# A change to a kernel

A Trainium2 kernel in raw Bass. Each change is traced through the code before it is run; then its result is given, and at the end why.

## The inputs

From the reference program:

~~~python
kernel_name = 'mk_metaformer_d1_conv_nchw256_r2_3d605d'
~~~

The reference program's inputs, by name, type and shape:

~~~text
x: float32 [16, 128, 32, 32]
L0_conv_m1_Win: float32 [2048, 1024]
L0_conv_m1_convw: float32 [1024, 1, 4]
L0_conv_m1_convb: float32 [1024]
L0_conv_m1_Wx: float32 [68, 1024]
L0_conv_m1_Wdt: float32 [1024, 64]
L0_conv_m1_bdt: float32 [1024]
L0_conv_m1_Alog: float32 [1024, 2]
L0_conv_m1_D: float32 [1024]
L0_conv_m1_Wout: float32 [1024, 1024]
L0_conv_m2_Win: float32 [2048, 1024]
L0_conv_m2_convw: float32 [1024, 1, 4]
L0_conv_m2_convb: float32 [1024]
L0_conv_m2_Wx: float32 [68, 1024]
L0_conv_m2_Wdt: float32 [1024, 64]
L0_conv_m2_bdt: float32 [1024]
L0_conv_m2_Alog: float32 [1024, 2]
L0_conv_m2_D: float32 [1024]
L0_conv_m2_Wout: float32 [1024, 1024]
L0_conv_ln1_g: float32 [1024]
L0_conv_ln1_b: float32 [1024]
L0_conv_ln2_g: float32 [1024]
L0_conv_ln2_b: float32 [1024]
L0_conv_W_mid: float32 [128, 128]
L0_conv_W_spa: float32 [1024, 1024]
L0_conv_b_spa: float32 [1024]
L0_conv_W_res: float32 [128, 128]
L0_ffn_W_gat: float32 [128, 16]
L0_ffn_att_src: float32 [4, 4]
L0_ffn_att_dst: float32 [4, 4]
L0_ffn_b_gat: float32 [16]
L0_ffn_ln_gamma: float32 [16]
L0_ffn_ln_beta: float32 [16]
L0_ffn_W1: float32 [4, 128, 256]
L0_ffn_b1: float32 [4, 256]
L0_ffn_W2: float32 [4, 256, 128]
L0_ffn_b2: float32 [4, 128]
L0_ffn_edge_index: int32 [2, 524288]
~~~

## The kernel

This version passes the check below. Parts that the changes do not touch are left out, as marked.

~~~python
from contextlib import ExitStack
import concourse.bass as bass
from concourse import mybir
ALU = mybir.AluOpType
ACT = mybir.ActivationFunctionType
AX = mybir.AxisListType
F32 = mybir.dt.float32
BF16 = mybir.dt.bfloat16
I32 = mybir.dt.int32
P = 128
B, C, S = 16, 128, 1024
NT = B * C
KC = S // P
DTR, NST, DCONV = 64, 2, 4
XD = DTR + 2 * NST
QW = 512
NQ = NT // QW
HALF = S // QW
M = B * S
NE = 524288
BINS = M // P
HEADS, EXP = 4, 4
CH = 8
QC = 4
QF = CH * QC
QUADS = NE // (P * QF)
EC = 4
CE = EC * P
CHUNKS = NE // CE + BINS + 8
SLOTS = CHUNKS * CE
SRC_BITS = 15
NO_NODE = M
EMPTY = (P << SRC_BITS) | NO_NODE
FAR = float(1 << 20)
BIG = 1e30
ROW = 32
FH = 2
D2 = 256
# ... lines 39 to 45 stand in the diff
        self.eng, self.sem, self.base, self.n = eng, sem, base, 0
    def mark(self, ins):
        self.n += 1
        ins.then_inc(self.sem, 1)
        return self.n
    def wait(self, mark):
        self.eng.wait_ge(self.sem, self.base + mark)
    def __call__(self, ins, wait_apart=None):
        self.n += 1
        ins.then_inc(self.sem, 1)
        if wait_apart:
            wait_apart(self.eng, (self.sem, self.base + self.n))
        else:
            self.eng.wait_ge(self.sem, self.base + self.n)
    def end(self, per):
        assert self.n == per, (self.n, per)
def program(nc, a, stop=99):
    ctx = ExitStack()
    scr = a["scratch"]
    def sem(name):
        return ctx.enter_context(nc.semaphore(name))
    with ctx:
        def sb(name, shape, dt, where=None):
            return (where or ctx).enter_context(nc.sbuf_tensor(name, shape, dt))
        def ps(name, shape, dt, where=None):
            return (where or ctx).enter_context(nc.psum_tensor(name, shape, dt))
        slots_d, counts_d, r_d, sz_d, tab_d = (scr[k] for k in ("slots", "counts", "r", "sz", "tab"))
        s_passed = sem("s_passed")
        def wait_apart(eng, *waits):
            for sem_, n in waits:
                eng.wait_ge(sem_, n)
            eng.sem_inc(s_passed, 1)
        ident = sb("ident", [P, P], F32)
        ident_b = sb("ident_b", [P, P], BF16)
        iota_b = sb("iota_b", [P, P], BF16)
        ones = sb("ones", [P, P], F32)
        inv_c = sb("inv_c", [P, P], F32)
        eps5 = sb("eps5", [P, 1], F32)
        eps6 = sb("eps6", [P, 1], F32)
        s_const = sem("s_const")
        s_dst = sem("s_dst")
        s_split = sem("s_split")
        s_hot = [sem("s_hot0"), sem("s_hot1")]
        s_hist = [sem("s_hist0"), sem("s_hist1")]
        s_histall = sem("s_histall")
        s_fill = sem("s_fill")
        s_ck = sem("s_ck")
        s_sv = sem("s_sv")
        s_sp = sem("s_sp")
        s_cnt = sem("s_cnt")
        s_cd = sem("s_cd")
        xT = sb("xT", [P, KC, NT], F32)
        act = sb("act", [P, KC, NT], F32)
        x2 = xT[:].rearrange("p k n -> p (k n)")
        tokens = act[:].rearrange("p k n -> p (k n)")
        estack = ctx.enter_context(ExitStack())
        upper = sb("upper", [P, P], BF16, estack)
        lower = sb("lower", [P, P], BF16, estack)
        hot = sb("hot", [P, QC, CH, P], BF16, estack)
        q_bin = sb("q_bin", [P, QF], I32, estack)
        q_binf = sb("q_binf", [P, QF], F32, estack)
        q_far = sb("q_far", [P, QF], F32, estack)
        q_lo = sb("q_lo", [P, QF], I32, estack)
        q_wrap = sb("q_wrap", [P, QF], F32, estack)
        q_srcf = sb("q_srcf", [P, QF], F32, estack)
        q_src = sb("q_src", [P, QF], I32, estack)
        q_pack = sb("q_pack", [P, QF], I32, estack)
        rank_f = sb("rank_f", [P, CH], F32, estack)
        prod = sb("prod", [P, CH, P], BF16, estack)
        slot_i = sb("slot_i", [P, QC, CH], I32, estack)
        pack_i = sb("pack_i", [P, QC, CH], I32, estack)
        bstack = ctx.enter_context(ExitStack())
        base_row = sb("base_row", [1, CH * P], F32, bstack)
        with ExitStack() as st:
            chunk_bin = sb("chunk_bin", [1, CHUNKS + 1], I32, st)
            NCOL = QUADS * QF
            dst = tokens[:, 0:NCOL].bitcast(I32).rearrange("p (q f) -> p q f", f=QF)
            tmp_i = tokens[:, NCOL:2 * NCOL].bitcast(I32)
            hi_a = x2[:, 0:NCOL].bitcast(BF16)[:, 0:NCOL]
            hi_b = x2[:, NCOL:2 * NCOL].bitcast(BF16)[:, 0:NCOL]
            hot_a = sb("hot_a", [P, 2, CH, 4, QC * 8], BF16, st)
# ... lines 127 to 152 left out
            with nc.Block() as block:
                @block.sync
                def _(sp):
                    sp.dma_start(dst, a["edges"][1].rearrange("(q p f) -> p q f", p=P, f=QF)).then_inc(s_dst, 16)
# ... lines 157 to 206 left out
                def _(v):
# ... lines 208 to 219 left out
                    with v.Fori(0, GROUPS // 2) as g:
                        for x in range(2):
# ... lines 222 to 224 left out
                            for q in range(4):
                                v.tensor_tensor(hot_a[:, x, :, q, :].rearrange("p c (f a) -> p c f a", a=8),
                                                fa[:, q * QF:(q + 1) * QF].rearrange("p (c f) -> p c f", f=QC)
                                                .unsqueeze(3).to_broadcast([P, CH, QC, 8]),
                                                iota_b[:, 0:8].unsqueeze(1).unsqueeze(1)
                                                .to_broadcast([P, CH, QC, 8]), ALU.is_equal)
# ... lines 231 to 298 left out
        s_scat = [sem(f"s_scat{n}") for n in range(QC)]
        s_eck = sem("s_eck")
        EDGE_CK = 4
        edge_src = a["edges"][0].rearrange("(q p f) -> q p f", p=P, f=QF)
        edge_dst = a["edges"][1].rearrange("(q p f) -> q p f", p=P, f=QF)
        loads = [0]
        def edges_buffer(name, n, st):
            loads[0] += 1
            return sb("raw_" + name, [P, 2, n, QF], I32, st), loads[0]
        def edges_load(sp, raw, first, n):
            for i, edges in enumerate((edge_src, edge_dst)):
                sp.dma_start(raw[:, i, 0:n, :], edges[first:first + n].rearrange("q p f -> p q f")).then_inc(s_raw, 16)
        def edges_split(v, k, src, dst_):
# ... lines 312 to 316 left out
            ck(v.tensor_tensor(q_srcf[:], src, q_wrap[:], ALU.add))
            v.tensor_scalar(q_far[:], q_binf[:], float(BINS), FAR, ALU.is_ge, ALU.mult)
            ck(v.tensor_scalar(q_src[:], q_srcf[:], float(M - 1), 0.0, ALU.min, ALU.max))
            ck(v.tensor_tensor(q_pack[:], q_src[:], q_lo[:], ALU.bitwise_or))
            ck.end(EDGE_CK)
        def edges_hot(v, t):
            v.tensor_tensor(hot[:, t], iota_b[:].unsqueeze(1).to_broadcast([P, CH, P]),
                            q_binf[:].rearrange("p (c t) -> p t c", t=QC)[:, t, :].unsqueeze(2)
                            .to_broadcast([P, CH, P]), ALU.is_equal).then_inc(s_eh, 1)
        def edges_vector(v, k, t, raw=None, at=None):
            v.wait_ge(s_slot, QC * k + t)
            for x in range(2):
                v.wait_ge(s_rank[x], QC * k + t + 1)
                for c in range(4):
                    last = v.tensor_tensor_reduce(prod[:, 4 * x + c], hot[:, t, 4 * x + c, :],
                                                  rank_ps[:, x, c, :], 1.0, 0.0, ALU.mult, ALU.add,
                                                  rank_f[:, 4 * x + c:4 * x + c + 1])
                last.then_inc(s_ttr[x], 1)
            if t + 1 < QC:
                edges_hot(v, t + 1)
            v.wait_ge(s_ttr[0], QC * k + t + 1)
            v.wait_ge(s_ttr[1], QC * k + t + 1)
            v.wait_ge(s_scat[t], 16 * CH * k)
            v.tensor_copy(pack_i[:, t, :], q_pack[:].rearrange("p (c t) -> p t c", t=QC)[:, t, :])
            v.tensor_tensor(slot_i[:, t, :], rank_f[:],
                            q_far[:].rearrange("p (c t) -> p t c", t=QC)[:, t, :],
                            ALU.add).then_inc(s_slot, 1)
            if t == QC - 1 and raw is not None:
                tile, load = raw
                v.wait_ge(s_raw, 32 * load)
                v.wait_ge(s_slot, QC * k + QC)
                edges_split(v, k + 1, *(tile[:, i, bass.ds(at, 1), :].rearrange("p o f -> p (o f)") for i in range(2)))
                edges_hot(v, 0)
        def edges_tensor(t_, k, t):
            t_.wait_ge(s_eh, QC * k + t + 1)
            for x in range(2):
                t_.wait_ge(s_ttr[x], QC * k + t)
                t_.matmul(rank_ps[:, x], lower[:], hot[:, (t - 1) % QC, 4 * x:4 * x + 4, :],
                          start=False, stop=True, skip_group_check=True)
                t_.matmul(rank_ps[:, x], upper[:], hot[:, t, 4 * x:4 * x + 4, :],
                          start=False, stop=True, skip_group_check=True).then_inc(s_rank[x], 1)
        def edges_gpsimd(g, first, n):
            with g.Fori(first, first + n) as k:
                for t in range(QC):
                    wait_apart(g, (s_slot, QC * k + t + 1))
                    for c in range(CH):
                        g.indirect_dma_start(slots_d[:, :], bass.IndirectOffsetOnAxis(ap=slot_i[:, t, c:c + 1], axis=0),
                                             pack_i[:, t, c:c + 1], None, bounds_check=SLOTS - 1,
                                             oob_is_err=False).then_inc(s_scat[t], 16)
        s_base = sem("s_base")
        with ExitStack() as st, nc.Block() as block:
            raw, load = edges_buffer("first", 1, st)
            @block.tensor
            def _(t):
                for x in range(2):
                    last = t.matmul(rank_ps[:, x], ones[0:1, :], base_row[:, x * QW:(x + 1) * QW],
                                    start=True, stop=True)
                last.then_inc(s_base, 1)
                t.wait_ge(s_base, 1)
            @block.sync
            def _(sp):
                edges_load(sp, raw, 0, 1)
            @block.vector
            def _(v):
                v.wait_ge(s_raw, 32)
                edges_split(v, 0, raw[:, 0, 0, :], raw[:, 1, 0, :])
                edges_hot(v, 0)
        bstack.close()
        mstack = ctx.enter_context(ExitStack())
        conv_ps = ps("conv_ps", [P, 6, QW], F32, mstack)
        big = sb("big", [P, 4, NT], F32, mstack)
        x_in = a["x"].rearrange("b c h w -> b c (h w)")
        s_px = sem("s_px")
        s_pw = sem("s_pw")
        s_pv = sem("s_pv")
        s_pa = sem("s_pa")
        s_pp = sem("s_pp")
        s_pr = sem("s_pr")
        with ExitStack() as st, nc.Block() as block:
            xin = sb("xin", [P, S], F32, st)
# ... lines 397 to 415 stand in the diff
                with sp.Fori(0, B) as b:
                    sp.wait_ge(s_pv, NV * b)
                    sp.dma_start(xin[:], x_in[bass.ds(b, 1)].rearrange("o c s -> (o c) s")).then_inc(s_px, 16)
                    sp.wait_ge(s_pa, NA * b + 6)
                    sp.dma_start(r_d[bass.ds(b, 1)].rearrange("o c s -> (o c) s"), r2[:]).then_inc(s_pr, 16)
                sp.wait_ge(s_pr, 16 * B)
            @block.vector
            def _(v):
                with v.Fori(0, B) as b:
                    v.wait_ge(s_px, 16 * b + 16)
# ... lines 426 to 438 stand in the diff
                    s.wait_ge(s_pv, NV * b + 1)
                    s.activation(sq[:], xc[:], ACT.Square).then_inc(s_pa, 1)
                    s.wait_ge(s_pp, NP * b + 2)
                    s.wait_ge(s_pa, NA * b + 1)
                    s.activation(sq[:], flat(pb), ACT.Sqrt, bias=eps6[:, 0:1]).then_inc(s_pa, 1)
                    s.wait_ge(s_pp, NP * b + 3)
                    s.activation(xs[:], flat(pc).rearrange("p (k n) -> p k n", k=KC), ACT.Copy).then_inc(s_pa, 1)
                    s.activation(xT[:, :, bass.ds(b * P, P)], flat(pc).rearrange("p (k n) -> p k n", k=KC),
                                 ACT.Copy).then_inc(s_pa, 1)
                    s.wait_ge(s_pp, NP * b + 4)
                    s.activation(r1[:], flat(pa), ACT.Silu).then_inc(s_pa, 1)
                    s.wait_ge(s_pp, NP * b + 5)
                    s.wait_ge(s_pr, 16 * b)
                    s.activation(r2[:], flat(pb), ACT.Silu).then_inc(s_pa, 1)
            @block.tensor
            def _(t):
                t.wait_ge(s_pw, 48)
                with t.Fori(0, B) as b:
                    t.wait_ge(s_px, 16 * b + 16)
                    t.wait_ge(s_pa, NA * b)
# ... lines 459 to 476 stand in the diff
                            t.matmul(pa[:, h], xs[:, k, :], w_spa[:, k, h * QW:(h + 1) * QW],
# ... lines 478 to 492 stand in the diff
            lstack = ExitStack()
            layer_sems = []
            def sem_l(name):
                layer_sems.append(nc.alloc_semaphore(name=name))
                return layer_sems[-1]
            conv_w = sb("conv_w" + n, [P, KC, DCONV], F32, lstack)
            conv_b = sb("conv_b" + n, [P, KC], F32, lstack)
            dt_b = sb("dt_b" + n, [P, KC], F32, lstack)
            rate = sb("rate" + n, [P, KC, NST], F32, lstack)
            skip = sb("skip" + n, [P, KC], F32, lstack)
            s_small = sem_l("s_small" + n)
            s_w = [sem_l(f"s_w{x}{n}") for x in range(2)]
            s_jdone = [sem_l(f"s_jdone{x}{n}") for x in range(2)]
            s_mm = [sem_l(f"s_mm{x}{n}") for x in range(2)]
            s_ev = [sem_l(f"s_ev{x}{n}") for x in range(2)]
            s_zev = [sem_l(f"s_zev{x}{n}") for x in range(2)]
            s_cv = [sem_l(f"s_cv{x}{n}") for x in range(2)]
            s_cch = sem_l("s_cch" + n)
            s_pad = sem_l("s_pad" + n)
            s_u = sem_l("s_u" + n)
            s_zs = [sem_l(f"s_zs{x}{n}") for x in range(2)]
            s_rate = sem_l("s_rate" + n)
            with ExitStack() as st, nc.Block() as block:
                raw = edges_buffer("in" + n, KC * QUADS_P1, st)
                w_in = big[:].rearrange("p k n -> p (k n)")[:, 0:4 * S].rearrange(
                    "p (x z k n) -> p x z k n", x=2, z=2, k=KC)
                w_x = sb("w_x" + n, [P, 2, XD], F32, st)
                padded = [sb(f"padded{x}{n}", [P, 4, P + DCONV - 1], F32, st) for x in range(2)]
                acc = [sb(f"acc{x}{n}", [P, 4, P], F32, st) for x in range(2)]
                zst = [sb(f"zst{x}{n}", [P, QW], F32, st) for x in range(2)]
                bank = [conv_ps[:, 4, :], conv_ps[:, 5, :]]
                JJ = KC // 2
                @block.sync
                def _(sp):
                    edges_load(sp, raw[0], quads + 1, KC * QUADS_P1)
                    for dst_, src_ in ((conv_w[:], w["convw"].rearrange("(k p) o t -> p k (o t)", p=P)),
                                       (conv_b[:], w["convb"].rearrange("(k p) -> p k", p=P)),
                                       (dt_b[:], w["bdt"].rearrange("(k p) -> p k", p=P)),
                                       (rate[:], w["Alog"].rearrange("(k p) t -> p k t", p=P)),
                                       (skip[:], w["D"].rearrange("(k p) -> p k", p=P))):
                        with nc.allow_non_contiguous_dma(reason="small parameters, one to a partition"):
                            sp.dma_start(dst_, src_).then_inc(s_small, 16)
                    with sp.Fori(0, JJ) as jj:
                        for x in range(2):
                            j = 2 * jj + x
                            sp.wait_ge(s_jdone[x], jj)
                            for z in range(2):
                                sp.dma_start(w_in[:, x, z], w["WinT"].rearrange("(k p) n -> p k n", p=P)
                                             [:, :, bass.ds(j * P + z * S, P)]).then_inc(s_w[x], 16)
                            sp.dma_start(w_x[:, x], w["WxT"][bass.ds(j * P, P), :]).then_inc(s_w[x], 16)
                            for q in range(NQ):
                                sp.wait_ge(s_zev[q % 2], 4 * jj + 2 * x + q // 2 + 1)
                                sp.dma_start(sz_d[bass.ds(j, 1), :, q * QW:(q + 1) * QW]
                                             .rearrange("o p n -> (o p) n"), zst[q % 2][:]).then_inc(s_zs[q % 2], 16)
                    for x in range(2):
                        sp.wait_ge(s_zs[x], 16 * KC * 2)
                @block.vector
                def _(v):
                    for x in range(2):
                        v.memset(padded[x][:], 0.0).then_inc(s_pad, 1)
                    v.wait_ge(s_small, 80)
                    with v.Fori(0, KC) as j:
                        ck = Chain(v, s_cch, 8 * j)
                        for z in range(2):
                            for q in range(NQ):
                                edges_vector(v, quads + 2 * j + z, q, raw, 2 * j + z)
                                if z:
                                    continue
                                x = q % 2
                                v.wait_ge(s_ev[x], 2 * j + q // 2 + 1)
                                for tap in (2, 1, 0):
                                    op = v.scalar_tensor_tensor(
                                        out=acc[x][:], in0=padded[x][:, :, tap:tap + P],
                                        scalar=conv_w[:, bass.ds(j, 1), tap:tap + 1].rearrange("p k t -> p (k t)"),
                                        in1=acc[x][:], op0=ALU.mult, op1=ALU.add)
                                    if tap:
                                        ck(op)
                                    else:
                                        op.then_inc(s_cv[x], 1)
                        ck.end(8)
# ... lines 573 to 607 left out
                def _(t):
# ... lines 609 to 612 left out
                    with t.Fori(0, JJ) as jj:
                        for x_ in range(2):
                            t.wait_ge(s_w[x_], 48 * jj + 48)
                            for z in range(2):
                                for q in range(NQ):
# ... lines 618 to 631 left out
                                    edges_tensor(t, quads + 2 * (2 * jj + x_) + z, q)
# ... lines 633 to 639 left out
                def _(g):
                    edges_gpsimd(g, quads, KC * QUADS_P1)
            quads += KC * QUADS_P1
# ... lines 643 to 654 left out
            with ExitStack() as st, nc.Block() as block:
                dbl = sb("dbl" + n, [XD, NT], F32, st)
                raw = edges_buffer("scan" + n, KC * QUADS_P2, st)
# ... lines 658 to 662 left out
                @block.sync
                def _(sp):
                    edges_load(sp, raw[0], quads + 1, KC * QUADS_P2)
                    with sp.Fori(0, JJ) as jj:
                        for x_ in range(2):
                            j = 2 * jj + x_
                            for q in range(NQ):
                                x = q % 2
                                sp.wait_ge(s_y[x], 4 * jj + 2 * x_ + q // 2)
                                if q == 1:
                                    sp.dma_start(w_dt[:, x_], w["WdtT"][:, bass.ds(j * P, P)]).then_inc(s_wdt[x_], 16)
                                sp.dma_start(gz[x], sz_d[bass.ds(j, 1), :, q * QW:(q + 1) * QW]
                                             .rearrange("o p n -> (o p) n")).then_inc(s_gz[x], 16)
                @block.tensor
                def _(t):
                    t.wait_ge(s_dbl, 1)
                    for r in range(2 * NST):
                        for q in range(NQ):
                            i = r * NQ + q
                            if i >= 2:
                                t.wait_ge(s_spev, i - 1)
                            t.matmul(bank[i % 2], ident[0:XD, DTR + r:DTR + r + 1].to_broadcast([XD, P]),
                                     dbl[:, q * QW:(q + 1) * QW], start=True, stop=True).then_inc(s_sp2, 1)
                    t.wait_ge(s_spev, 4 * NQ)
                    with t.Fori(0, JJ) as jj:
                        for x_ in range(2):
                            t.wait_ge(s_wdt[x_], 16 * jj + 16)
                            def dt_product(q):
                                x = q % 2
                                t.wait_ge(s_soft[x], 4 * jj + 2 * x_ + q // 2)
                                t.matmul(bank[x], w_dt[:, x_, :], dbl[0:DTR, q * QW:(q + 1) * QW],
                                         start=True, stop=True).then_inc(s_dtmm[x], 1)
                            dt_product(0)
                            for q in range(NQ):
                                if q + 1 < NQ:
                                    dt_product(q + 1)
                                for e in range(QUADS_P2 * q, QUADS_P2 * (q + 1)):
                                    edges_tensor(t, quads + (2 * jj + x_) * QUADS_P2 + e // QC, e % QC)
                @block.scalar
                def _(s):
                    s.activation(dbl[:].rearrange("p (q n) -> p q n", q=NQ), conv_ps[0:XD, 0:NQ, :],
                                 ACT.Copy).then_inc(s_dbl, 1)
                    for i in range(2 * NST * NQ):
                        s.wait_ge(s_sp2, i + 1)
                        s.activation(big[:, i // NQ, (i % NQ) * QW:(i % NQ + 1) * QW], bank[i % 2],
                                     ACT.Copy).then_inc(s_spev, 1)
                    with s.Fori(0, KC) as j:
                        ck = Chain(s, s_ach, 2 * NQ * j)
                        def softplus(q):
                            x = q % 2
                            wait_apart(s, (s_dtmm[x], 2 * j + q // 2 + 1), (s_y[x], 2 * j + q // 2))
                            bias = dt_b[:, bass.ds(j, 1)]
                            s.activation(relu[x], bank[x], ACT.Relu, bias=bias)
                            ck(s.activation(soft[x], bank[x], ACT.Abs, bias=bias))
                            ck(s.activation(soft[x], soft[x], ACT.Exp, scale=-1.0))
                            s.activation(soft[x], soft[x], ACT.Ln, bias=1.0).then_inc(s_soft[x], 1)
                        def decay(q):
                            x = q % 2
                            wait_apart(s, (s_dt[x], 2 * j + q // 2 + 1))
                            for i, d in enumerate((dec0, dec1)):
                                last = s.activation(d[x], soft[x], ACT.Exp,
                                                    scale=rate[:, bass.ds(j, 1), i:i + 1].rearrange("p k t -> p (k t)"))
                            last.then_inc(s_decay[x], 1)
                        softplus(0)
                        for q in range(1, NQ):
                            softplus(q)
                            decay(q - 1)
                        decay(NQ - 1)
                        ck.end(2 * NQ)
                @block.vector
                def _(v):
                    VCK = 8 * NQ
                    with v.Fori(0, KC) as j:
                        ck = Chain(v, s_vch, VCK * j)
                        def edges(e):
                            edges_vector(v, quads + j * QUADS_P2 + e // QC, e % QC, raw, j * QUADS_P2 + e // QC)
                        for q in range(NQ):
                            x = q % 2
                            cols = slice(q * QW, (q + 1) * QW)
                            u = act[:, bass.ds(j, 1), cols].rearrange("p k n -> p (k n)")
# ... lines 743 to 749 stand in the diff
                            ck(v.tensor_tensor(h1[x], dtu[x], bm1, ALU.mult))
                            v.wait_ge(s_decay[x], 2 * j + q // 2 + 1)
                            for d in (dec0, dec1):
                                op = v.memset(d[x].rearrange("p (b n) -> p b n", n=P)[:, :, 0:1], 0.0)
# ... lines 754 to 760 stand in the diff
                            ck(v.tensor_tensor(h0[x], h0[x], h1[x], ALU.add))
                            ck(v.scalar_tensor_tensor(out=h0[x], in0=u, scalar=skip[:, bass.ds(j, 1)], in1=h0[x],
                                                      op0=ALU.mult, op1=ALU.add))
# ... lines 764 to 770 stand in the diff
                    edges_gpsimd(g, quads, KC * QUADS_P2)
            quads += KC * QUADS_P2
            s_wo = sem_l("s_wo" + n)
            s_gb = sem_l("s_gb" + n)
            s_oa = sem_l("s_oa" + n)
            s_op = sem_l("s_op" + n)
            s_ov = sem_l("s_ov" + n)
            s_ox = sem_l("s_ox" + n)
            with ExitStack() as st, nc.Block() as block:
                raw = edges_buffer("out" + n, B, st)
                if m == 2:
                    raw = (raw[0], raw[1] + 1)
                ys = sb("ys" + n, [P, KC, P], F32, st)
                sn = sb("sn" + n, [P, S], F32, st)
                ln_g = sb("ln_g" + n, [P, S], F32, st)
                ln_b = sb("ln_b" + n, [P, S], F32, st)
                stats = sb("stats" + n, [P, HALF, 6], F32, st)
                mv = sb("mv" + n, [P, 2], F32, st)
                dev = sb("dev" + n, [P, 1], F32, st)
                rstd = sb("rstd" + n, [P, 1], F32, st)
                w_mid = sb("w_mid" + n, [P, P], F32, st)
                rb = sb("rb" + n, [P, S], F32, st)
                xb = sb("xb" + n, [P, S], F32, st)
                w_out = big[:].rearrange("p k n -> p (k n)").rearrange("p (k n) -> p k n", k=KC)
                po, pt = conv_ps[:, 0:2, :], conv_ps[:, 2:4, :]
                NA, NP, NV = 3, 2 if m == 1 else 1, 8 if m == 1 else 10
                @block.sync
                def _(sp):
                    if m == 1:
                        edges_load(sp, raw[0], quads + 1, B)
                    else:
                        edges_load(sp, raw[0], quads + 1, B - 1)
                        edges_load(sp, raw[0][:, :, B - 1:B, :], quads, 1)
                    sp.dma_start(w_out, w["WoutT"].rearrange("(k p) n -> p k n", p=P)).then_inc(s_wo, 16)
                    sp.dma_start(ln_g[:], a[f"ln{m}_g"].rearrange("(o n) -> o n", o=1).partition_broadcast(P)
                                 .rearrange("p o n -> p (o n)")).then_inc(s_gb, 16)
                    sp.dma_start(ln_b[:], a[f"ln{m}_b"].rearrange("(o n) -> o n", o=1).partition_broadcast(P)
                                 .rearrange("p o n -> p (o n)")).then_inc(s_gb, 16)
                    if m == 1:
                        sp.dma_start(w_mid[:], a["w_midT"]).then_inc(s_wo, 16)
                    else:
                        with sp.Fori(0, B) as b:
                            sp.wait_ge(s_ov, NV * b)
                            sp.dma_start(rb[:], r_d[bass.ds(b, 1)].rearrange("o c s -> (o c) s")).then_inc(s_ox, 16)
                            sp.dma_start(xb[:], x_in[bass.ds(b, 1)].rearrange("o c s -> (o c) s")).then_inc(s_ox, 16)
                @block.scalar
                def _(s):
                    with s.Fori(0, B) as b:
                        wait_apart(s, (s_op, NP * b))
                        s.activation(ys[:], act[:, :, bass.ds(b * P, P)], ACT.Copy).then_inc(s_oa, 1)
                        s.wait_ge(s_ov, NV * b + 3)
                        s.activation(dev[:], mv[:, 1:2], ACT.Sqrt, bias=eps5[:, 0:1]).then_inc(s_oa, 1)
                        if m == 1:
                            wait_apart(s, (s_op, NP * b + 2))
                            s.activation(xT[:, :, bass.ds(b * P, P)],
                                         pt.rearrange("p h n -> p (h n)").rearrange("p (k n) -> p k n", k=KC),
                                         ACT.Silu).then_inc(s_oa, 1)
                        else:
                            s.wait_ge(s_ov, NV * b + 8)
                            s.activation(rb[:], rb[:], ACT.Silu).then_inc(s_oa, 1)
                @block.tensor
                def _(t):
                    t.wait_ge(s_wo, 32 if m == 1 else 16)
                    with t.Fori(0, B) as b:
                        t.wait_ge(s_oa, NA * b + 1)
                        t.wait_ge(s_ov, NV * b)
                        for h in range(HALF):
                            for k in range(KC):
                                last = t.matmul(po[:, h], ys[:, k, :], w_out[:, k, h * QW:(h + 1) * QW],
                                                start=(k == 0), stop=(k == KC - 1))
                            if h:
                                last.then_inc(s_op, 1)
                            edges_tensor(t, quads + b, h)
                        edges_tensor(t, quads + b, 2)
                        if m == 1:
                            t.wait_ge(s_ov, NV * b + NV)
                            t.wait_ge(s_oa, NA * b)
                            for k in range(KC):
                                last = t.matmul(pt[:, k // 4, (k % 4) * P:(k % 4 + 1) * P], sn[:, k * P:(k + 1) * P],
                                                w_mid[:], start=True, stop=True)
                            last.then_inc(s_op, 1)
                        edges_tensor(t, quads + b, 3)
                @block.vector
                def _(v):
                    v.wait_ge(s_gb, 32)
                    with v.Fori(0, B) as b:
                        ck = Chain(v, s_ov, NV * b)
                        edges_vector(v, quads + b, 0)
                        edges_vector(v, quads + b, 1)
# ... lines 860 to 873 left out
                        else:
# ... lines 875 to 877 left out
                            ck(v.tensor_tensor(x2[:, bass.ds(b * S, S)], rb[:], xb[:], ALU.add))
                            v.sem_inc(s_ov, 1)
                        edges_vector(v, quads + b, 2)
                        edges_vector(v, quads + b, 3, raw, b)
                @block.gpsimd
                def _(g):
                    edges_gpsimd(g, quads, B * QUADS_OUT)
            quads += B * QUADS_OUT
# ... lines 886 to 888 left out
        assert quads == QUADS, quads
# ... lines 890 to 911 left out
        with ExitStack() as st, nc.Block() as block:
            stat_ps = ps("stat_ps", [P, 2, HALF, QW], F32, st)
            h_ps = ps("h_ps", [P, KC, H16], F32, st)
            tn = sb("tn", [P, S], F32, st)
            dv = sb("dv", [P, S], F32, st)
# ... lines 917 to 930 left out
            def _(sp):
                for n in range(QC):
# ... lines 933 to 940 left out
                with sp.Fori(0, B) as b:
                    sp.wait_ge(s_tv, NV * b + 13)
                    sp.dma_start(tab_d[bass.ds(b * S, S), :].rearrange("(t p) f -> p t f", p=P),
                                 rows[:]).then_inc(s_tab, 16)
                sp.wait_ge(s_tab, 16 * B + 16)
            @block.vector
            def _(v):
# ... lines 948 to 951 left out
                with v.Fori(0, B) as b:
# ... lines 953 to 956 left out
                    ck(v.tensor_tensor(tn[:], x2[:, bass.ds(b * S, S)], mean_ps, ALU.subtract))
# ... lines 958 to 983 left out
                    ck.end(NV - 1)
            @block.scalar
            def _(s):
                with s.Fori(0, B) as b:
# ... lines 988 to 993 left out
                    s.activation(tokens[:, bass.ds(b * S, S)], tn[:], ACT.Copy).then_inc(s_ta, 1)
            @block.tensor
            def _(t):
                t.wait_ge(s_tw, 64)
                with t.Fori(0, B) as b:
                    t.wait_ge(s_tv, NV * b)
                    for h in range(HALF):
                        last = t.matmul(stat_ps[:, 0, h], inv_c[:], x2[:, bass.ds(b * S + h * QW, QW)],
# ... lines 1002 to 1033 left out
        with ExitStack() as st, nc.Block() as block:
# ... lines 1035 to 1107 left out
            def _(v):
# ... lines 1109 to 1112 left out
                def hand_on(first):
                    for x, reg in enumerate(handed):
                        v.reg_mov(reg, bins[first + x])
# ... lines 1116 to 1211 left out
                pre, per = ck.n, SL * 15
                with v.Fori(0, rounds(v)) as i:
                    ck = Chain(v, s_gch, pre + per * i)
# ... lines 1215 to 1217 left out
                    ck.end(per)
# ... lines 1219 to 1382 left out
        with ExitStack() as st, nc.Block() as block:
# ... lines 1384 to 1399 left out
            def _(sp):
# ... lines 1401 to 1405 left out
                with sp.Fori(0, B) as b:
# ... lines 1407 to 1410 left out
                for h in range(HALF):
                    sp.wait_ge(s_out[h], 16 * B)
            @block.scalar
            def _(s):
                s.wait_ge(s_mw, 64)
                with s.Fori(0, B) as b:
# ... lines 1417 to 1432 left out
            def _(v):
                with v.Fori(0, B) as b:
# ... lines 1435 to 1450 left out
            def _(t):
                t.wait_ge(s_mw, 64)
                with t.Fori(0, B) as b:
# ... lines 1454 to 1486 left out
SCRATCH = (("slots", (SLOTS, 1), I32), ("counts", (CH, P), F32), ("bins", (1, CHUNKS + 1), I32),
           ("r", (B, C, S), F32), ("sz", (KC, P, NT), F32), ("tab", (M + 1, ROW), F32))
def layouts(inputs):
# ... lines 1490 to 1493 left out
    got = {"x": inputs["x"], "edges": inputs[f + "edge_index"]}
# ... lines 1495 to 1506 left out
def kernel(**inputs):
# ... lines 1508 to 1516 left out
    aps["out"] = nc.dram_tensor("out", (B, C, 32, 32), F32, kind="ExternalOutput").ap()
    program(nc, aps)
    return run_bass_kernel_spmd(nc, [arrays], core_ids=[0]).results[0]["out"]
~~~

## The check

Each version is built for the chip and then run in the instruction-level simulator with its race detector on. The run must end, and the outputs must be finite and agree with the reference within bounds. A version can fail by a data race, a semaphore race, a deadlock, NaN or inf, wrong values, a read of memory that it has not written, or a refusal by the build. The simulator fills memory that was never written with NaN and refuses most reads of bytes that still belong to an earlier tile.

## Change 1, to the kernel above

~~~diff
--- before.py
+++ after.py
@@ -39,7 +39,8 @@
 SL_LOG = 3
 SL = 1 << SL_LOG
 QUADS_P1 = 2
-QUADS_P2 = 3
+QUADS_P2 = 2
+QUADS_PRE = 2
 QUADS_OUT = 1
 class Chain:
     def __init__(self, eng, sem, base=0):
@@ -397,19 +398,21 @@
             xc = sb("xc", [P, S], F32, st)
             sq = sb("sq", [P, S], F32, st)
             xs = sb("xs", [P, KC, P], F32, st)
-            r1 = sb("r1", [P, S], F32, st)
+            r1 = big[:, 0, 0:S]
             r2 = sb("r2", [P, S], F32, st)
             b_spa = sb("b_spa", [1, S], F32, st)
-            raw = edges_buffer("pre", B, st)
+            raw = edges_buffer("pre", B * QUADS_PRE, st)
             w_res = sb("w_res", [P, P], F32, st)
             w_spa = act[:].rearrange("p k n -> p (k n)")[:, 0:KC * S].rearrange("p (k n) -> p k n", k=KC)
             pa, pb, pc = (conv_ps[:, 2 * n:2 * n + 2, :] for n in range(3))
             NV, NA, NP = 3, 6, 5
             def flat(t):
                 return t.rearrange("p h n -> p (h n)")
+            def edge_steps(b, first, end):
+                return [(QUADS_PRE * b + e // QC, e % QC) for e in range(first, end)]
             @block.sync
             def _(sp):
-                edges_load(sp, raw[0], 1, B)
+                edges_load(sp, raw[0], 1, B * QUADS_PRE)
                 sp.dma_start(w_spa, a["w_spaT"].rearrange("(k p) n -> p k n", p=P)).then_inc(s_pw, 16)
                 sp.dma_start(b_spa[:], a["b_spa"].rearrange("(o n) -> o n", o=1)).then_inc(s_pw, 16)
                 sp.dma_start(w_res[:], a["w_resT"]).then_inc(s_pw, 16)
@@ -426,13 +429,14 @@
                     v.wait_ge(s_pp, NP * b + 1)
                     v.wait_ge(s_pa, NA * b)
                     v.tensor_tensor(xc[:], xin[:], flat(pa), ALU.subtract).then_inc(s_pv, 1)
-                    edges_vector(v, b, 0)
+                    for quad, e in edge_steps(b, 0, 1):
+                        edges_vector(v, quad, e)
                     v.wait_ge(s_pa, NA * b + 2)
                     v.reciprocal(sq[:], sq[:]).then_inc(s_pv, 1)
                     v.wait_ge(s_pv, NV * b + 2)
                     v.tensor_tensor(xc[:], xc[:], sq[:], ALU.mult).then_inc(s_pv, 1)
-                    for n in range(1, QC):
-                        edges_vector(v, b, n, raw, b)
+                    for quad, e in edge_steps(b, 1, QUADS_PRE * QC):
+                        edges_vector(v, quad, e, raw, quad)
             @block.scalar
             def _(s):
                 with s.Fori(0, B) as b:
@@ -459,18 +463,21 @@
                     for h in range(HALF):
                         last = t.matmul(pa[:, h], inv_c[:], xin[:, h * QW:(h + 1) * QW], start=True, stop=True)
                     last.then_inc(s_pp, 1)
-                    edges_tensor(t, b, 0)
+                    for quad, e in edge_steps(b, 0, 1):
+                        edges_tensor(t, quad, e)
                     t.wait_ge(s_pa, NA * b + 1)
                     for h in range(HALF):
                         last = t.matmul(pb[:, h], inv_c[:], sq[:, h * QW:(h + 1) * QW], start=True, stop=True)
                     last.then_inc(s_pp, 1)
-                    edges_tensor(t, b, 1)
+                    for quad, e in edge_steps(b, 1, 2):
+                        edges_tensor(t, quad, e)
                     t.wait_ge(s_pv, NV * b + 3)
                     for k in range(KC):
                         last = t.transpose(pc[:, k // 4, (k % 4) * P:(k % 4 + 1) * P], xc[:, k * P:(k + 1) * P],
                                            ident[:])
                     last.then_inc(s_pp, 1)
-                    edges_tensor(t, b, 2)
+                    for quad, e in edge_steps(b, 2, 4):
+                        edges_tensor(t, quad, e)
                     t.wait_ge(s_pa, NA * b + 3)
                     for h in range(HALF):
                         for k in range(KC):
@@ -478,15 +485,18 @@
                                      start=(k == 0), stop=False)
                         last = t.matmul(pa[:, h], ones[0:1, :], b_spa[:, h * QW:(h + 1) * QW], start=False, stop=True)
                     last.then_inc(s_pp, 1)
-                    edges_tensor(t, b, 3)
+                    for quad, e in edge_steps(b, 4, 6):
+                        edges_tensor(t, quad, e)
                     t.wait_ge(s_pa, NA * b + 5)
                     for h in range(HALF):
                         last = t.matmul(pb[:, h], w_res[:], r1[:, h * QW:(h + 1) * QW], start=True, stop=True)
                     last.then_inc(s_pp, 1)
+                    for quad, e in edge_steps(b, 6, QUADS_PRE * QC):
+                        edges_tensor(t, quad, e)
             @block.gpsimd
             def _(g):
-                edges_gpsimd(g, 0, B)
-        quads = B
+                edges_gpsimd(g, 0, B * QUADS_PRE)
+        quads = B * QUADS_PRE
         for m in (1, 2):
             w = {k: a[f"m{m}_{k}"] for k in ("WinT", "convw", "convb", "WxT", "WdtT", "bdt", "Alog", "D", "WoutT")}
             n = f"_{m}"
@@ -743,7 +753,7 @@
                             bm0, bm1, cm0, cm1 = (big[:, i, cols] for i in range(4))
                             v.wait_ge(s_soft[x], 2 * j + q // 2 + 1)
                             v.tensor_tensor(soft[x], soft[x], relu[x], ALU.add).then_inc(s_dt[x], 1)
-                            edges(3 * q)
+                            edges(2 * q)
                             v.wait_ge(s_dt[x], 2 * j + q // 2 + 1)
                             ck(v.tensor_tensor(dtu[x], soft[x], u, ALU.mult))
                             v.tensor_tensor(h0[x], dtu[x], bm0, ALU.mult)
@@ -754,7 +764,7 @@
                             ck(op)
                             v.tensor_tensor_scan(h0[x], dec0[x], h0[x], 0.0, ALU.mult, ALU.add)
                             scanned = ck.mark(v.tensor_tensor_scan(h1[x], dec1[x], h1[x], 0.0, ALU.mult, ALU.add))
-                            edges(3 * q + 1)
+                            edges(2 * q + 1)
                             ck.wait(scanned)
                             v.tensor_tensor(h0[x], h0[x], cm0, ALU.mult)
                             ck(v.tensor_tensor(h1[x], h1[x], cm1, ALU.mult))
@@ -764,7 +774,6 @@
                             v.wait_ge(s_gz[x], 32 * j + 16 * (q // 2) + 16)
                             ck(v.tensor_tensor(u, h0[x], gz[x], ALU.mult))
                             v.sem_inc(s_y[x], 1)
-                            edges(3 * q + 2)
                         ck.end(8 * NQ)
                 @block.gpsimd
                 def _(g):
~~~

### Trace

1. The diff, hunk by hunk.
- Constants: `QUADS_P2` goes from 3 to 2, and `QUADS_PRE = 2` is new.
- Pre block buffers: `r1` becomes `big[:, 0, 0:S]`. `raw` holds `B * QUADS_PRE` quads, `edge_steps` is added, and `edges_load` takes 32 quads.
- Pre vector: step 0, then steps 1 to 7, with raw index `quad`.
- Pre tensor: groups 0, 1, 2-3, 4-5, 6-7, the last one after the final `pb` product.
- Pre gpsimd runs over 32 quads, and `quads = B * QUADS_PRE`.
- Scan vector: `edges(2 * q)`, `edges(2 * q + 1)`, and `edges(3 * q + 2)` removed.

2. Does the total still match `assert quads == QUADS`? QUADS = 524288 / (128 * 32) = 128. Before: 16 + 2 * (16 + 24 + 16) = 128. Now: 32 + 2 * (16 + 16 + 16) = 128. The assert holds.

3. Does each quad's data arrive at the raw index read for it? The pre load is `edges_load(sp, raw[0], 1, 32)`, so index i holds quad i + 1. At t = 3, `edges_split(v, k + 1, ... bass.ds(at, 1))` runs with at = k.
- b = 0: step 3 has quad 0 and splits quad 1 from index 0. Step 7 has quad 1 and splits quad 2 from index 1.
- b = 7: quads 14 and 15 split 15 and 16.
- b = 15: quads 30 and 31 split 31 and 32, the last from index 31 of 32.

The next block starts at quads = 32 and loads from 33, which continues the sequence. In the scan of m = 1, quads = 48, the load covers 49 to 64, and indices are 2j + e // 4, at most 15. In the last out block quads = 112; `edges_load(sp, raw[0], quads + 1, B - 1)` takes 113 to 127, and the last slot takes 112 again. Nothing leaves the edge arrays.

4. Step 0 passes no `raw`. That matters only at `t == QC - 1`, and step 0 has t = 0. The number of load calls is unchanged, so `v.wait_ge(s_raw, 32 * load)` keeps its targets; pre has load 2 and waits for 64, which is two loads of two DMAs each.

5. Could pre stall through the new order? Tensor step e waits `s_eh` >= 8b + e + 1 and `s_ttr[x]` >= 8b + e; vector step e waits `s_rank[x]` >= 8b + e + 1. So T(e) needs V(e-1), and V(e) needs T(e).
- b = 0: mean product, T0; vector subtracts and does V0. Scalar squares after pv 1; tensor waits pa 1, makes pb, then T1, whose V0 is already ahead of vector's wait for pa 2.
- Sqrt needs only pp 2. Vector then reaches pv 3 without T1, and the transpose follows.
- T2, T3 need V1, V2, and vector has no foreign wait left. The pa 3 wait needs pp 3, issued before T2. T4 needs the split after V3, which needs `s_raw` 64 and slot 4.
- The pa 5 wait needs pp 4, issued before T4. The last `pb` product gives pp 5, then T6, T7.
- b = 1: vector waits px 32 and pp 6. The SP engine starts xin at pv 3, but its loop first passes `s_pa` 6, which needs pp 5. That precedes T6. No cycle appears; b = 15 has the same shape with larger constants.

6. Is the hot ring still guarded across two quads per trip? T(e) reads `hot[:, t]` and `hot[:, (t - 1) % QC]`; V(e) writes slot t + 1 only after ranks e + 1. The slot being written was last read by T(e-2) through `lower`, and that is covered. `pack_i[:, t]` and `slot_i[:, t]` are rewritten after `v.wait_ge(s_scat[t], 16 * CH * k)`; for k = 31 this is 3968, all scatters of quads 0 to 30 in that column. Gpsimd issues 32 quads of 8 per column, or 4096, which the first step at k = 32 demands. Counts agree.

7. `r1` in `big`: legality and lifetime. The slice is [128, 1024] F32 with row step 8192, in SBUF, with dim 0 stepping one row of the tensor. Scalar may write it, and TensorE may read it as the moving operand in two 512-column pieces. `s.activation(r1[:], flat(pa), ACT.Silu)` writes it before the matmul that waits for pa 6b + 5, so the first read follows a write. Rewriting at trip b + 1 waits for `s_pp` >= 5(b+1) + 4, beyond the reader's 5b + 5.

8. Does anything else touch `big` then? In the pre block `w_spa` lies in `act`, and the printed lines use no other part of `big`. The next user is the `w_in` DMA in the following block, over columns 0 to 4095 of the flat tile, which covers `r1`. The last matmul read gives pp 80; scalar waits for it before r2 and gives pa 96; SP waits `s_pa` >= NA * 15 + 6 = 96. SP is the queue that later issues `w_in`, so the overwrite is ordered by semaphores alone.

9. Space in pre. `raw` grows from 2 * 16 * 32 * 4 = 4096 bytes to 8192 per partition; `r1` gave back 1024 * 4 = 4096. The net is zero. The scan tile falls from 6144 to 4096 bytes.

10. The raw load uses 128-byte runs: 128 * 32 = 4096 per DMA, about 256 per engine, far below the 65,535 stated by the Trainium skill's page DMA: Bandwidth & Descriptors.

11. Scan counts. Tensor runs `range(QUADS_P2 * q, QUADS_P2 * (q + 1))`: 0-1, 2-3, 4-5, 6-7. Vector runs 2q, 2q + 1, the same eight. The bound on tensor was meant as quads yet serves as steps per q; with NQ = QC = 4 both are 2, so that coincidence is harmless.

12. Scan deadlock by hand for j = 0. Tensor: dt0, dt1, T0, T1, dt2, T2, T3, dt3, T4 to T7. Softplus 0 and 1 need dt0, dt1 and y at 0. V0 needs T0; decay 0 follows softplus 1; V1 needs T1; then y[0] = 1. Softplus 2 needs dt2 (after T1) and y[0] = 1, and decay 1 follows. V2 needs T2, V3 needs T3, and y[1] becomes 1. Softplus 3 needs dt3 (after T3) and y[1] = 1. T6 and T7 pair with V6 and V7, then y[1] = 2. For j = 1 the `w_dt` DMA waits y[1] >= 2, reached without any later tensor work. Trip 7 repeats with 14 added.

13. Did the removed `edges(3 * q + 2)` shield anything? Its neighbours are `v.sem_inc(s_y[x], 1)`, behind a waited `ck` on u, and the next `v.wait_ge(s_soft[x], ...)`. The next add uses the other half, and every previous operand was completed by `ck`. The chain has eight marks per q, so `ck.end(8 * NQ)` holds. Where `soft`, `relu`, `h0` and the rest lie (lines 658 to 662) is left out, but their accesses keep the same semaphores.

14. Weighing. Totals, raw indices, both interleavings and the scatter counts agree. The riskiest new access is `r1` inside `big`, closed against the `w_in` overwrite by `sp.wait_ge(s_pa, NA * b + 6)` and within the loop by scalar's wait for `NP * b + 4`. The remaining doubt is in the omitted placements. The forecast is a pass.

Verdict before the run: it passes the check (chance of passing: 91 in 100).

### Result

The version passed the check.

## Why change 1 passed

A near version was refused by the build:

~~~text
AssertionError: ran out of SBUF while allocating tensor raw_pre (dt.int32[128, 2, 32, 32]); need 8192B, have 6144B (base=223200, top=229344)
  line 1528, in kernel: program(nc, aps)
  line 404, in program: raw = edges_buffer("pre", B * QUADS_PRE, st)
  line 308, in edges_buffer: return sb("raw_" + name, [P, 2, n, QF], I32, st), loads[0]
  line 70, in sb: return (where or ctx).enter_context(nc.sbuf_tensor(name, shape, dt))
~~~

From that version to this one:

~~~diff
--- before.py
+++ after.py
@@ -399,5 +399,5 @@
             sq = sb("sq", [P, S], F32, st)
             xs = sb("xs", [P, KC, P], F32, st)
-            r1 = sb("r1", [P, S], F32, st)
+            r1 = big[:, 0, 0:S]
             r2 = sb("r2", [P, S], F32, st)
             b_spa = sb("b_spa", [1, S], F32, st)
@@ -754,5 +754,5 @@
                             v.wait_ge(s_soft[x], 2 * j + q // 2 + 1)
                             v.tensor_tensor(soft[x], soft[x], relu[x], ALU.add).then_inc(s_dt[x], 1)
-                            edges(3 * q)
+                            edges(2 * q)
                             v.wait_ge(s_dt[x], 2 * j + q // 2 + 1)
                             ck(v.tensor_tensor(dtu[x], soft[x], u, ALU.mult))
@@ -765,5 +765,5 @@
                             v.tensor_tensor_scan(h0[x], dec0[x], h0[x], 0.0, ALU.mult, ALU.add)
                             scanned = ck.mark(v.tensor_tensor_scan(h1[x], dec1[x], h1[x], 0.0, ALU.mult, ALU.add))
-                            edges(3 * q + 1)
+                            edges(2 * q + 1)
                             ck.wait(scanned)
                             v.tensor_tensor(h0[x], h0[x], cm0, ALU.mult)
@@ -775,5 +775,4 @@
                             ck(v.tensor_tensor(u, h0[x], gz[x], ALU.mult))
                             v.sem_inc(s_y[x], 1)
-                            edges(3 * q + 2)
                         ck.end(8 * NQ)
                 @block.gpsimd
~~~

Space decides the case. `edges_buffer("pre", B * QUADS_PRE, st)` needs 2 * 32 * 32 * 4 = 8192 bytes per partition, where the passing kernel needed 4096. The near version kept `r1 = sb("r1", [P, S], F32, st)`, allocated before `raw`, and the message reports 6144 bytes left. With `r1 = big[:, 0, 0:S]`, the 4096 bytes of `r1` come back: 10240 are free, `raw` leaves 2048, and `w_res` takes 512. The old 4096-byte `raw` fitted in the same 6144. The limit comes from the message and the sizes from the code.

The alias must also be safe. `big` is allocated before this block, and the printed pre-block lines use no other part of it. ScalarE writes `r1` before `t.wait_ge(s_pa, NA * b + 5)` lets the product read it. The next write waits for `NP * b + 4` of the next trip, which is past the read's increment. The later `w_in` DMA covers the same bytes. SP reaches it only after `sp.wait_ge(s_pa, NA * b + 6)`, and the `r2` activation behind that count waits for `NP * b + 5`, the last read of `r1`.

On a chip. No chip run of this version is shown, and a pass in the simulator leaves that open.

The trace in hindsight. The forecast was right. Step 9 decided the space: `raw` grows by 4096 bytes and `r1` returns 4096, so the net is zero. Steps 7 and 8 closed the alias. Step 9 formed only the net, not the total; the message supplies it, 6144 bytes before `raw` with `r1` still allocated, so 1536 remain after `w_res`. Steps 13 and 14 left the placement of `soft`, `relu` and `h0` open because those lines are left out. The pass settles that for the simulator only.

To carry over. When a change doubles a staging buffer and moves a temporary into a tile allocated earlier, add the bytes both ways in allocation order. Then find the wait that orders the temporary's last read before its next write and before the host tile's next user.
